# A change to a kernel

A Trainium2 kernel in raw Bass. Each change is traced through the code before it is run; then its result is given, and at the end why.

## The inputs

The reference program's inputs, by name, type and shape:

~~~text
x: float32 [3125, 64]
src: int32 [100000]
dst: int32 [100000]
edge_attr_32: float32 [100000, 32]
edge_attr_64: float32 [100000, 64]
edge_attr_9: float32 [100000, 9]
edge_weight: float32 [100000]
L0_gnn_Wq: float32 [64, 128]
L0_gnn_Cqk: float32 [64, 9, 128]
L0_gnn_Cv: float32 [64, 9, 128]
L0_gnn_k_w1: float32 [64, 64]
L0_gnn_k_b1: float32 [64]
L0_gnn_k_w2: float32 [64, 128]
L0_gnn_k_b2: float32 [128]
L0_gnn_v_w1: float32 [64, 64]
L0_gnn_v_b1: float32 [64]
L0_gnn_v_w2: float32 [64, 128]
L0_gnn_v_b2: float32 [128]
L0_gnn_W_out: float32 [128, 64]
L0_gnn_W_self: float32 [64, 64]
L0_gnn_gamma: float32 [64]
L0_gnn_beta: float32 [64]
L1_gnn_W_w: float32 [64, 64]
L1_gnn_W_b: float32 [64]
L1_gnn_attn_w: float32 [128, 4]
L1_gnn_attn_b: float32 [4]
L1_gnn_decay_rate: float32 [1]
L1_gnn_proj_w: float32 [256, 64]
L1_gnn_proj_b: float32 [64]
L1_gnn_ln_g: float32 [64]
L1_gnn_ln_b: float32 [64]
L2_gnn_W1: float32 [3, 64, 64]
L2_gnn_W2: float32 [3, 64, 64]
L2_gnn_gamma: float32 [3, 64]
L2_gnn_beta: float32 [3, 64]
L2_gnn_eps: float32 [3]
L3_gnn_W_msg1: float32 [160, 128]
L3_gnn_b_msg1: float32 [128]
L3_gnn_g_msg: float32 [128]
L3_gnn_be_msg: float32 [128]
L3_gnn_W_msg2: float32 [128, 128]
L3_gnn_b_msg2: float32 [128]
L3_gnn_W_upd1: float32 [192, 128]
L3_gnn_b_upd1: float32 [128]
L3_gnn_g_upd: float32 [128]
L3_gnn_be_upd: float32 [128]
L3_gnn_W_upd2: float32 [128, 64]
L3_gnn_b_upd2: float32 [64]
~~~

## The kernel

This version passes the check below. Parts that the changes do not touch are left out, as marked.

~~~python
from contextlib import ExitStack
import numpy as np
import concourse.bass as bass
from concourse import mybir
F32 = mybir.dt.float32
I32 = mybir.dt.int32
ALU = mybir.AluOpType
ACT = mybir.ActivationFunctionType
AX_X = mybir.AxisListType.X
P = 128
N, D, E = 3125, 64, 100000
NB = 25
# ... lines 13 to 15 left out
CH = SC // P
T = 2 * -(-E // (2 * SC))
# ... lines 18 to 21 left out
HEADS0, DH0 = 8, 16
HEADS1 = 4
S9 = 9
ZPAIRS = (S9 + 1) // 2
W0 = P + HEADS0
# ... lines 27 to 34 left out
    def at(self, n):
        return n + self.base
    def passed(self, n):
        self.base += n
def known_ge(t, k):
    return t >= k if isinstance(t, int) else True
def known_lt(t, k):
    return t < k if isinstance(t, int) else True
def run_steps(eng, body, steps, before=0, after=0, first=4):
# ... lines 44 to 50 left out
def build(nc, a, out):
    with ExitStack() as top:
# ... lines 53 to 56 left out
        rows0 = dram("rows0", (EP + 1, W0))
# ... lines 58 to 64 left out
        def sb(ctx, name, shape, dt=F32):
            return ctx.enter_context(nc.sbuf_tensor(name, shape, dt))
        bank = [top.enter_context(nc.psum_tensor(f"bank{i}", [P, 512], F32)) for i in range(8)]
# ... lines 68 to 72 left out
        ident = sb(top, "ident", [P, P])
# ... lines 74 to 125 left out
        def turn(jobs):
# ... lines 127 to 132 left out
            with nc.Block() as block:
                @block.tensor
                def _(pe):
                    for k, (src, dst, w, back, g, n) in enumerate(work):
                        if k >= 2:
                            pe.wait_ge(emptied.h, emptied.at(k - 1))
                        for j in range(n):
                            if back:
                                mm = nc.tensor.transpose(bank[k % 2][:, j * w:(j + 1) * w],
                                                         src[:, (g + j) * P:(g + j + 1) * P], ident[0:w, 0:w])
                            else:
                                mm = nc.tensor.transpose(bank[k % 2][0:w, j * P:(j + 1) * P],
                                                         src[:, g + j, :], ident[:])
                        mm.then_inc(turned.h, 1)
# ... lines 147 to 157 left out
        def product_T(terms, m, dst, func=ACT.Copy):
            made, emptied = S("turned"), S("emptied")
            cuts = [(c, min(512, NP - c)) for c in range(0, NP, 512)]
            with nc.Block() as block:
                @block.tensor
                def _(pe):
                    for k, (c, n) in enumerate(cuts):
                        if k >= 2:
                            pe.wait_ge(emptied.h, emptied.at(k - 1))
                        for j, (lhsT, rhs) in enumerate(terms):
                            mm = nc.tensor.matmul(bank[k % 2][0:m, 0:n], lhsT, rhs[:, c:c + n],
                                                  start=(j == 0), stop=(j == len(terms) - 1))
                        mm.then_inc(made.h, 1)
# ... lines 171 to 177 left out
        def product_rows(terms, w, dst, bias=None):
# ... lines 179 to 181 left out
            with nc.Block() as block:
                @block.tensor
                def _(pe):
                    for k, (g, n) in enumerate(cuts):
                        if k >= 2:
                            pe.wait_ge(emptied.h, emptied.at(k - 1))
                        for b in range(n):
                            for j, (tform, weights) in enumerate(terms):
                                mm = nc.tensor.matmul(bank[k % 2][:, b * w:(b + 1) * w],
                                                      tform[:, (g + b) * P:(g + b + 1) * P], weights,
                                                      start=(j == 0), stop=(j == len(terms) - 1))
                        mm.then_inc(made.h, 1)
# ... lines 194 to 264 left out
        def prepare():
            ZW = EP * D // P // 16
            with ExitStack() as ctx:
# ... lines 268 to 278 left out
                before = sb(ctx, "before", [P, 2, NB])
# ... lines 280 to 287 left out
                load_all([(ident[:], a["ident"]), (xn[:], node_rows(a["x"], D)),
# ... lines 289 to 293 left out
                with nc.Block() as block:
# ... lines 295 to 354 left out
                        chain(dve, nc.vector.tensor_scalar(flag[:], edge[:, 0, :], float(HALF), None, ALU.is_lt))
                        chain(dve, nc.vector.tensor_tensor(crosses[:], flag[:], flag2[:], ALU.mult))
                    @block.scalar
                    def _(act):
                        act.wait_ge(made.h, made.at(1))
                        nc.scalar.activation(stat[2][:, 0:1], stat[0][:, 0:1], ACT.Exp, scale=-1.0).then_inc(expd.h, 1)
                        act.wait_ge(expd.h, expd.at(1))
                        nc.scalar.activation(stat[1][:, 0:1], stat[2][:, 0:1], ACT.Ln, bias=1.0).then_inc(expd.h, 1)
                        act.wait_ge(made.h, made.at(2))
                        nc.scalar.activation(ew[:], ew[:], ACT.Exp).then_inc(expd.h, 1)
                    @block.sync
                    def _(sp):
                        sp.wait_ge(zeroed.h, zeroed.at(1))
                        for k in range(16):
                            sp.dma_start(dst_first[0:EP, :].rearrange("(k p c) d -> k p (c d)", k=16, p=P)[k],
                                         zero[:]).then_inc(sent.h, 16)
                        sp.wait_ge(made.h, made.at(1))
                        row = lambda d: d.rearrange("(p c) -> p c", c=NC_)
                        sp.dma_start(row(keep_mul), same[:]).then_inc(sent.h, 16)
                        sp.dma_start(row(reset_add), reset[:]).then_inc(sent.h, 16)
                        sp.dma_start(rows0[EP:EP + 1, :], zero[0:1, 0:W0]).then_inc(sent.h, 16)
                        sp.dma_start(rows1[EP:EP + 1, :], zero[0:1, 0:W1]).then_inc(sent.h, 16)
                        sp.dma_start(rows2[HALF:HALF + 1, :], zero[0:1, 0:2 * D]).then_inc(sent.h, 16)
                        sp.dma_start(rows3[EP:EP + 1, :], zero[0:1, 0:HID]).then_inc(sent.h, 16)
                        sp.wait_ge(expd.h, expd.at(3))
                        sp.dma_start(row(decay_row), ew[:]).then_inc(sent.h, 16)
                        sp.wait_ge(sent.h, sent.at(16 * 23))
                made.passed(2)
                expd.passed(3)
                rd.passed(32 * NB)
                sent.passed(16 * 23)
                zeroed.passed(1)
                counted.passed(1)
                iota.passed(1)
        def gather_step(pool, t, par, i, what, steps, idx_in, slots_free, gathered):
            if not (known_ge(t, 0) and known_lt(t, steps)):
                return
            pool.wait_ge(idx_in[par].h, idx_in[par].at((i + 1) * 16))
            if known_ge(t, 2):
                for sem in slots_free:
                    pool.wait_ge(sem.h, sem.at(t - 1))
            nc.gpsimd.sem_inc(S("pool_turn").h, 1)
            for dst, table, index in what(par):
                nc.gpsimd.indirect_dma_start(out=dst, out_offset=None, in_=table,
                                             in_offset=bass.IndirectOffsetOnAxis(ap=index, axis=0)
                                             ).then_inc(gathered[par].h, 16)
        def edges(d, t):
            return d[bass.ds(t * SC, SC)]
        def layer0_edges():
            with ExitStack() as ctx:
                ck = sb(ctx, "ck", [P, ZPAIRS, P])
                cv = sb(ctx, "cv", [P, ZPAIRS, P])
                w1 = sb(ctx, "w1", [D, 2 * D])
                b1 = sb(ctx, "b1", [P, 1])
# ... lines 409 to 415 stand in the diff
                ef = sb(ctx, "ef", [D, 2, SC])
                sh = sb(ctx, "sh", [P, 2, ZPAIRS, SC])
                z = sb(ctx, "z", [P, 2, ZPAIRS, SC])
                rst = sb(ctx, "rst", [P, 2, SC])
                hid = sb(ctx, "hid", [P, 2, SC])
                wk = sb(ctx, "wk", [P, SC])
                wv = sb(ctx, "wv", [P, SC])
                kw = sb(ctx, "kw", [P, SC])
                qk = sb(ctx, "qk", [P, SC])
                val = sb(ctx, "val", [P, 2, SC])
                mx = sb(ctx, "mx", [P, 2, SC + 1])
                arg = sb(ctx, "arg", [P, 2, 2 * SC])
                pd = sb(ctx, "pd", [P, 2, 2 * SC])
                pv = sb(ctx, "pv", [P, SC])
                num = sb(ctx, "num", [P, 2, SC])
                den = sb(ctx, "den", [P, 2, SC])
                o = sb(ctx, "o", [P, 2, CH, W0])
                pairs = [(ck[0:D, j, :], a["Cqk"][2 * j]) for j in range(ZPAIRS)]
                pairs += [(ck[D:P, j, :], a["Cqk"][2 * j + 1]) for j in range(ZPAIRS - 1)]
                pairs += [(cv[0:D, j, :], a["Cv"][2 * j]) for j in range(ZPAIRS)]
                pairs += [(cv[D:P, j, :], a["Cv"][2 * j + 1]) for j in range(ZPAIRS - 1)]
# ... lines 437 to 443 stand in the diff
                gathered, stored = ([S(f"{n}{j}") for j in range(2)] for n in ("gathered", "stored"))
                xT, qT, h_ps, hid_ok, wk_ps, wk_ok, wv_ps, wv_ok = (S(n) for n in (
                    "xT", "qT", "h_ps", "hid_ok", "wk_ps", "wk_ok", "wv_ps", "wv_ok"))
                z_ok, k_ps, v_ps, kw_ok, qk_ok, s_ps, mx_ok, arg_ok = (S(n) for n in (
                    "z_ok", "k_ps", "v_ps", "kw_ok", "qk_ok", "s_ps", "mx_ok", "arg_ok"))
                pd_ok, val_ok, pv_ok, scanned, o_ps, o_ok, tmp_ok, sub_ok = (S(n) for n in (
                    "pd_ok", "val_ok", "pv_ok", "scanned", "o_ps", "o_ok", "tmp_ok", "sub_ok"))
                def gathers(par):
                    for j in range(CH):
                        yield gx[:, par, j, :], tab_dup, idx[:, par, j:j + 1]
                    for j in range(CH):
                        yield gq[:, par, j, :], tab_q, idx[:, par, CH + j:CH + j + 1]
                with nc.Block() as block:
                    @block.sync
                    def _(sp):
                        def body(t, par, i):
                            if known_lt(t, T):
                                if known_ge(t, 2):
                                    sp.wait_ge(gathered[par].h, gathered[par].at(i * (16 * 2 * CH)))
                                sp.dma_start(idx[:, par, :], a["idx"][bass.ds(t, 1)].rearrange("t p j -> p (t j)")).then_inc(idx_in[par].h, 16)
                                if known_ge(t, 2):
                                    sp.wait_ge(h_ps.h, h_ps.at(t - 1))
                                sp.dma_start(ef[:, par, :], a["ef"][:, bass.ds(t * SC, SC)]).then_inc(ef_in[par].h, 16)
                                if known_ge(t, 2):
                                    sp.wait_ge(z_ok.h, z_ok.at(t - 1))
                                sp.dma_start(sh[0:D, par, :, :], a["sh"][0:S9:2, bass.ds(t * SC, SC)].partition_broadcast(D)).then_inc(sh_in[par].h, 16)
                                sp.dma_start(sh[D:P, par, 0:ZPAIRS - 1, :], a["sh"][1:S9:2, bass.ds(t * SC, SC)].partition_broadcast(D)).then_inc(sh_in[par].h, 16)
                                if known_ge(t, 2):
                                    sp.wait_ge(arg_ok.h, arg_ok.at(t - 1))
                                sp.dma_start(rst[:, par, :], edges(reset_add, t).partition_broadcast(P)).then_inc(rst_in[par].h, 16)
                            if known_ge(t, 3):
                                u = t - 3
                                sp.wait_ge(o_ok.h, o_ok.at(u + 1))
                                sp.dma_start(rows0[bass.ds(u * SC, SC), :].rearrange("(c p) w -> p c w", p=P),
                                             o[:, 1 - par, :, :]).then_inc(stored[1 - par].h, 16)
                        run_steps(sp, body, T, after=3)
                        for j in range(2):
                            sp.wait_ge(stored[j].h, stored[j].at(16 * T2))
                    @block.gpsimd
                    def _(pool):
                        run_steps(pool, lambda t, par, i: gather_step(pool, t, par, i, gathers, T, idx_in, (xT, qT), gathered), T)
                    @block.tensor
                    def _(pe):
                        def heads_in(t, par, i):
                            pe.wait_ge(ef_in[par].h, ef_in[par].at((i + 1) * 16))
                            if known_ge(t, 1):
                                pe.wait_ge(hid_ok.h, hid_ok.at(t))
                            nc.tensor.matmul(bH[:], w1[:], ef[:, par, :], start=True, stop=True).then_inc(h_ps.h, 1)
                            pe.wait_ge(gathered[par].h, gathered[par].at((i + 1) * (16 * 2 * CH)))
                            if known_ge(t, 1):
                                pe.wait_ge(z_ok.h, z_ok.at(t))
                            for c in range(CH):
                                mm = nc.tensor.transpose(bX[:, c * P:(c + 1) * P], gx[:, par, c, :], ident[:])
                            mm.then_inc(xT.h, 1)
                        def queries_in(t, par, i):
                            if known_ge(t, 1):
                                pe.wait_ge(qk_ok.h, qk_ok.at(t))
# ... lines 501 to 512 stand in the diff
                            if mid:
                                pe.wait_ge(hid_ok.h, hid_ok.at(t + 1))
                                if isinstance(t, int) and t == 1:
                                    pe.wait_ge(wv_ok.h, wv_ok.at(1))
                                if known_ge(t, 2):
                                    pe.wait_ge(o_ok.h, o_ok.at(t - 1))
                                nc.tensor.matmul(bW[:], w2[0:D, :], hid[0:D, par, :], start=True, stop=True).then_inc(wk_ps.h, 1)
                            if known_lt(t, T - 1):
                                heads_in(*nxt)
                            if mid:
                                pe.wait_ge(wk_ok.h, wk_ok.at(t + 1))
                                nc.tensor.matmul(bW[:], w2[D:P, :], hid[D:P, par, :], start=True, stop=True).then_inc(wv_ps.h, 1)
# ... lines 525 to 538 stand in the diff
                                    pe.wait_ge(o_ok.h, o_ok.at(t - 1))
                                if mid:
                                    pe.wait_ge(wv_ok.h, wv_ok.at(t + 1))
# ... lines 542 to 550 stand in the diff
                    @block.scalar
                    def _(act):
                        def body(t, par, i):
                            mid = known_ge(t, 0) and known_lt(t, T)
                            if mid:
                                act.wait_ge(wk_ps.h, wk_ps.at(t + 1))
                                if known_ge(t, 1):
                                    act.wait_ge(kw_ok.h, kw_ok.at(t))
                                nc.scalar.activation(wk[:], bW[:], ACT.Identity, bias=b2[:, 0:1]).then_inc(wk_ok.h, 1)
                            if known_lt(t, T - 1):
                                act.wait_ge(h_ps.h, h_ps.at(t + 2))
                                if known_ge(t, 1):
                                    act.wait_ge(wv_ps.h, wv_ps.at(t))
                                nc.scalar.activation(hid[:, 1 - par, :], bH[:], ACT.Relu, bias=b1[:]).then_inc(hid_ok.h, 1)
                            if mid:
                                act.wait_ge(wv_ps.h, wv_ps.at(t + 1))
                                if known_ge(t, 1):
                                    act.wait_ge(val_ok.h, val_ok.at(t))
                                nc.scalar.activation(wv[:], bW[:], ACT.Identity, bias=b2[:, 1:2]).then_inc(wv_ok.h, 1)
                            if known_ge(t, 1):
                                act.wait_ge(o_ps.h, o_ps.at(t))
# ... lines 572 to 578 stand in the diff
                                if known_ge(t, 2):
                                    act.wait_ge(scanned.h, scanned.at(2 * (t - 1)))
                                nc.scalar.activation(pd[:, par, :], arg[:, par, :], ACT.Exp).then_inc(pd_ok.h, 1)
                        run_steps(act, body, T, before=1, after=1)
                    @block.vector
                    def _(dve):
                        nc.vector.memset(mx[:, 1, :], -BIG).then_inc(tmp_ok.h, 1)
                        nc.vector.memset(num[:, 1, :], 0.0).then_inc(tmp_ok.h, 1)
                        nc.vector.memset(den[:, 1, :], 0.0).then_inc(tmp_ok.h, 1)
                        dve.wait_ge(tmp_ok.h, tmp_ok.at(3))
                        tmp_ok.passed(3)
                        def body(t, par, i):
                            old = 1 - par
                            mid = known_ge(t, 0) and known_lt(t, T)
                            if known_lt(t, T - 1):
                                dve.wait_ge(xT.h, xT.at(t + 2))
                                dve.wait_ge(sh_in[old].h, sh_in[old].at((i + par + 1) * 32))
                                if known_ge(t, 1):
                                    dve.wait_ge(v_ps.h, v_ps.at(t))
                                nc.vector.tensor_tensor(z[:, old, 0:ZPAIRS - 1, :], bX[:].unsqueeze(1).to_broadcast([P, ZPAIRS - 1, SC]),
# ... lines 599 to 613 stand in the diff
                                if known_ge(t, 3):
                                    dve.wait_ge(o_ps.h, o_ps.at(t - 2))
                                nc.vector.tensor_tensor_scan(den[:, old, :], pd[:, old, SC:2 * SC], pd[:, old, 0:SC],
                                                             den[:, par, SC - 1:SC], ALU.mult, ALU.add).then_inc(scanned.h, 1)
                                dve.wait_ge(pv_ok.h, pv_ok.at(t))
# ... lines 619 to 627 stand in the diff
                                nc.vector.tensor_tensor_scan(mx[:, par, 1:SC + 1], rst[:, par, :], bS[:],
                                                             mx[:, old, SC:SC + 1], ALU.add, ALU.max).then_inc(mx_ok.h, 1)
                                dve.wait_ge(mx_ok.h, mx_ok.at(t + 1))
                                nc.vector.tensor_tensor(arg[:, par, SC:2 * SC], mx[:, par, 0:SC], rst[:, par, :], ALU.add).then_inc(sub_ok.h, 1)
                                nc.vector.tensor_tensor(arg[:, par, 0:SC], bS[:], mx[:, par, 1:SC + 1], ALU.subtract)
# ... lines 633 to 638 stand in the diff
                        s[j].passed(n * T2)
                for s in (xT, qT, h_ps, hid_ok, wk_ps, wk_ok, wv_ps, wv_ok, z_ok, k_ps, v_ps, kw_ok, qk_ok, s_ps,
                          mx_ok, arg_ok, pd_ok, val_ok, pv_ok, o_ps, o_ok, sub_ok):
                    s.passed(T)
                scanned.passed(2 * T)
        def layer1_edges():
            with ExitStack() as ctx:
                aw = sb(ctx, "aw", [P, HEADS1])
                lw = sb(ctx, "lw", [P, P])
                ab = sb(ctx, "ab", [P, 1])
                pick = sb(ctx, "pick1", [P, HEADS1])
                spread = sb(ctx, "spread1", [P, 2, P])
                idx = sb(ctx, "idx1", [P, 2, 2 * CH], I32)
                gx = sb(ctx, "gx1", [P, 2, CH, 2 * D])
                pair = sb(ctx, "pair1", [P, 2, SC])
                xs = sb(ctx, "xs1", [P, 2, SC])
                rst = sb(ctx, "rst1", [P, 2, SC])
                dec = sb(ctx, "dec1", [P, 2, SC])
                lr = sb(ctx, "lr1", [P, SC])
                sc = sb(ctx, "sc1", [P, SC])
                mx = sb(ctx, "mx1", [P, 2, SC + 1])
                arg = sb(ctx, "arg1", [P, 2, 2 * SC])
                pd = sb(ctx, "pd1", [P, 2, 2 * SC])
                pv = sb(ctx, "pv1", [P, 2, SC])
                num = sb(ctx, "num1", [P, 2, 2, SC])
                den = sb(ctx, "den1", [P, 2, SC])
                o = sb(ctx, "o1", [P, 2, CH, W1])
                load_all([(aw[0:D, :], a["attn_w"][D:2 * D, :]), (aw[D:P, :], a["attn_w"][0:D, :]), (pick[:], a["pick1"]),
                          (spread[:], a["spread1"].rearrange("r (g m) -> r g m", g=2))]
                         + [(ab[32 * h:32 * (h + 1), :], a["attn_b"][h:h + 1].partition_broadcast(32)) for h in range(HEADS1)])
                bA, bL, bP0, bD0, bP1, bD1, bO0, bO1 = bank
                idx_in, rst_in, dec_in, gathered, stored = ([S(f"{n}{j}") for j in range(2)] for n in (
                    "idx_in", "rst_in", "feat_in", "gathered", "stored"))
                aT, pair_ok, xs_ok, l_ps, lr_ok, sc_ok, mx_ok, sub_ok, arg_ok = (S(n) for n in (
                    "xT", "hid_ok", "wk_ok", "s_ps", "wv_ok", "kw_ok", "mx_ok", "sub_ok", "arg_ok"))
                pd_ok, f_ps, pv_ok, den_ok, scanned, o_ps, o_ok, tmp_ok = (S(n) for n in (
                    "pd_ok", "k_ps", "pv_ok", "qk_ok", "scanned", "o_ps", "o_ok", "tmp_ok"))
                def gathers(par):
                    for j in range(CH):
                        yield gx[:, par, j, D:2 * D], tab_row, idx[:, par, j:j + 1]
                    for j in range(CH):
                        yield gx[:, par, j, 0:D], tab_row, idx[:, par, CH + j:CH + j + 1]
                with nc.Block() as block:
                    @block.sync
                    def _(sp):
                        def body(t, par, i):
                            if known_lt(t, T):
                                if known_ge(t, 2):
                                    sp.wait_ge(gathered[par].h, gathered[par].at(i * (32 * CH)))
                                sp.dma_start(idx[:, par, :], a["idx"][bass.ds(t, 1)].rearrange("t p j -> p (t j)")).then_inc(idx_in[par].h, 16)
                                if known_ge(t, 2):
                                    sp.wait_ge(lr_ok.h, lr_ok.at(t - 1))
                                sp.dma_start(dec[:, par, :], edges(decay_row, t).partition_broadcast(P)).then_inc(dec_in[par].h, 16)
                                if known_ge(t, 2):
                                    sp.wait_ge(sub_ok.h, sub_ok.at(t - 1))
# ... lines 694 to 706 left out
                    def _(pe):
                        pe.wait_ge(tmp_ok.h, tmp_ok.at(1))
                        def turn_in(t, par, i):
# ... lines 710 to 712 left out
                            for c in range(CH):
                                mm = nc.tensor.transpose(bA[:, c * P:(c + 1) * P], gx[:, par, c, :], ident[:])
                            mm.then_inc(aT.h, 1)
                        def body(t, par, i):
# ... lines 717 to 724 left out
                            if known_ge(t, 1) and known_lt(t, T + 1):
# ... lines 726 to 728 left out
                                for g, bp, bd in ((0, bP0, bD0), (1, bP1, bD1)):
                                    nc.tensor.matmul(bp[:], spread[:, g, :], pd[:, old, 0:SC], start=True, stop=True)
                                    mm = nc.tensor.matmul(bd[:], spread[:, g, :], pd[:, old, SC:2 * SC], start=True, stop=True)
                                mm.then_inc(f_ps.h, 1)
                            if known_lt(t, T - 1):
                                turn_in(t + 1, old, i + par)
                            if known_ge(t, 2):
# ... lines 736 to 741 left out
                                for c in range(CH):
                                    nc.tensor.matmul(bL[:, c * HEADS1:(c + 1) * HEADS1], den[:, par, c * P:(c + 1) * P], pick[:],
                                                     start=True, stop=True)
                                for g, b in ((0, bO0), (1, bO1)):
                                    for c in range(CH):
                                        mm = nc.tensor.transpose(b[:, c * P:(c + 1) * P], num[:, par, g, c * P:(c + 1) * P], ident[:])
                                mm.then_inc(o_ps.h, 1)
                        run_steps(pe, body, T, before=1, after=2)
                    @block.scalar
                    def _(act):
                        def body(t, par, i):
                            mid = known_ge(t, 0) and known_lt(t, T)
                            if mid:
# ... lines 755 to 773 left out
                            if mid:
                                act.wait_ge(arg_ok.h, arg_ok.at(t + 1))
# ... lines 776 to 781 left out
                    def _(dve):
# ... lines 783 to 787 left out
                        nc.vector.memset(den[:, 1], 0.0).then_inc(tmp_ok.h, 1)
                        dve.wait_ge(tmp_ok.h, tmp_ok.at(4))
                        def body(t, par, i):
                            old = 1 - par
                            if known_ge(t, 1):
# ... lines 793 to 795 left out
                                nc.vector.tensor_tensor_scan(den[:, old, :], pd[:, old, SC:2 * SC], pd[:, old, 0:SC],
                                                             den[:, par, SC - 1:SC], ALU.mult, ALU.add).then_inc(den_ok.h, 1)
                            if known_ge(t, 0) and known_lt(t, T):
# ... lines 799 to 814 left out
                                nc.vector.tensor_tensor(arg[:, par, SC:2 * SC], arg[:, par, SC:2 * SC], mx[:, par, 1:SC + 1],
                                                        ALU.subtract).then_inc(arg_ok.h, 1)
# ... lines 817 to 831 left out
                for s in (aT, pair_ok, xs_ok, l_ps, lr_ok, sc_ok, mx_ok, sub_ok, arg_ok, pd_ok, f_ps, pv_ok, den_ok, o_ps, o_ok):
                    s.passed(T)
                scanned.passed(2 * T)
        def layer2_edges(layer):
            with ExitStack() as ctx:
# ... lines 837 to 848 left out
                with nc.Block() as block:
# ... lines 850 to 872 left out
                    def _(pe):
                        def body(t, par, i):
                            if known_lt(t, T2):
# ... lines 876 to 878 left out
                                for c in range(CH):
                                    mm = nc.tensor.transpose(bank[par][:, c * P:(c + 1) * P], gx[:, par, c, :], ident[:])
                                mm.then_inc(xT.h, 1)
                            if known_ge(t, 1):
# ... lines 883 to 885 left out
                                for c in range(CH):
                                    mm = nc.tensor.transpose(bank[3 - par][:, c * P:(c + 1) * P], sums[:, 1 - par, c * P:(c + 1) * P], ident[:])
                                mm.then_inc(o_ps.h, 1)
# ... lines 889 to 918 left out
        def layer3_edges():
            EF = 32
            with ExitStack() as ctx:
# ... lines 922 to 956 left out
                aT, src_ok, dst_ok, h_ps, sq_ok, ssum_ok, var_ok, rstd_ok, nrm_ok = (S(n) for n in (
                    "xT", "hid_ok", "z_ok", "h_ps", "wk_ok", "v_ps", "wv_ok", "pd_ok", "kw_ok"))
                t_ps, si_ok, scanned, o_ps, o_ok = (S(n) for n in ("k_ps", "pv_ok", "scanned", "o_ps", "o_ok"))
# ... lines 960 to 962 left out
                with nc.Block() as block:
# ... lines 964 to 1014 left out
                    def _(pe):
                        def body(t, par, i):
                            old = 1 - par
                            if known_lt(t, T - 1):
# ... lines 1019 to 1023 left out
                                for c in range(CH):
                                    mm = nc.tensor.transpose(bA[old][:, c * P:(c + 1) * P], gx[:, old, c, :], ident[:])
                                mm.then_inc(aT.h, 1)
                            if known_ge(t, 2) and known_lt(t, T + 2):
# ... lines 1028 to 1030 left out
                                for c in range(CH):
                                    mm = nc.tensor.transpose(bT[par][:, c * P:(c + 1) * P], nrm[:, par, c * P:(c + 1) * P], ident[:])
                                mm.then_inc(t_ps.h, 1)
                            if known_ge(t, 0) and known_lt(t, T):
# ... lines 1035 to 1039 left out
                                for c in range(CH):
                                    cut_c = slice(c * P, (c + 1) * P)
                                    nc.tensor.matmul(bH[par][:, cut_c], pair[:, par, cut_c], wab[:], start=True, stop=False)
                                    mm = nc.tensor.matmul(bH[par][:, cut_c], ea[:, par, cut_c], wc[:], start=False, stop=True)
                                mm.then_inc(h_ps.h, 1)
                            if known_ge(t, 3):
# ... lines 1046 to 1048 left out
                                for c in range(CH):
                                    mm = nc.tensor.transpose(bO[old][:, c * P:(c + 1) * P], sums[:, old, c * P:(c + 1) * P], ident[:])
                                mm.then_inc(o_ps.h, 1)
# ... lines 1052 to 1138 left out
        with ExitStack() as ctx:
            g0 = sb(ctx, "g0", [P, NB, W0])
            rden = sb(ctx, "rden0", [P, NB, HEADS0])
# ... lines 1142 to 1151 left out
            vector_step(
                lambda: nc.vector.tensor_scalar(rden[:], g0[:, :, P:W0], 1e-16, None, ALU.add),
                lambda: nc.vector.reciprocal(rden[:], rden[:]),
                *[(lambda h=h: nc.vector.tensor_tensor(
                    upd[:, :, h * DH0:(h + 1) * DH0], g0[:, :, h * DH0:(h + 1) * DH0],
                    rden[:, :, h:h + 1].to_broadcast([P, NB, DH0]), ALU.mult)) for h in range(HEADS0)])
# ... lines 1158 to 1235 left out
                product_T([(w12[:, 3 + layer, :], uT[:])], D, zT[:], ACT.Relu)
                batch_norm(zT[:], gb[:, layer:layer + 1], gb[:, 3 + layer:4 + layer], uT[:], hT[:])
                turn([(uT[:], hn[:], D, True)])
            vector_step(lambda: nc.vector.tensor_tensor(xn[:], xn[:], hn[:], ALU.add))
        pre_norm()
        turn([(hn[:], hT[:], D, False)])
        store_tables([(node_rows(tab_row, D), hn[:])])
        put_first_rows(hn)
        layer3_edges()
        with ExitStack() as ctx:
            g3 = sb(ctx, "g3", [P, NB, HID])
            gT = sb(ctx, "gT3", [P, NP])
            agg = sb(ctx, "agg3", [P, NB, HID])
            wm2 = sb(ctx, "wm2", [HID, HID])
            wu1a = sb(ctx, "wu1a", [D, HID])
            wu1b = sb(ctx, "wu1b", [HID, HID])
            wu2 = sb(ctx, "wu2", [HID, D])
            rows = sb(ctx, "brow3", [P, 4, HID])
            b_u2 = sb(ctx, "b_u2", [P, D])
            load_all([(wm2[:], a["W_msg2"]), (wu1a[:], a["W_upd1"][0:D, :]), (wu1b[:], a["W_upd1"][D:D + HID, :]),
                      (wu2[:], a["W_upd2"]), (b_u2[:], a["b_upd2"].partition_broadcast(P))]
                     + [(rows[:, k, :], a[n].partition_broadcast(P)) for k, n in enumerate(("b_msg2", "b_upd1", "g_upd", "be_upd"))])
            read_rows([(rows3, last_row, g3)])
            turn([(g3[:], gT[:], P, False)])
            product_rows([(gT[:], wm2[:])], HID, agg[:])
            row = lambda k: rows[:, k, :].unsqueeze(1).to_broadcast([P, NB, HID])
            vector_step(
                lambda: nc.vector.tensor_tensor(g3[:], row(0), degree[:].unsqueeze(2).to_broadcast([P, NB, HID]), ALU.mult),
                lambda: nc.vector.tensor_tensor(agg[:], agg[:], g3[:], ALU.add))
            turn([(agg[:], gT[:], P, False)])
            product_rows([(hT[:], wu1a[:]), (gT[:], wu1b[:])], HID, agg[:], bias=rows[:, 1, :])
            rs_sem, sd_sem = S("var_ready"), S("root_ready")
            with nc.Block() as block:
                @block.vector
                def _(dve):
                    norm_rows(dve, agg[:], HID, g3[:], tmp_n[:], rs_sem, sd_sem)
                    chain(dve, nc.vector.tensor_tensor(g3[:], g3[:], row(2), ALU.mult))
                    nc.vector.tensor_tensor(g3[:], g3[:], row(3), ALU.add).then_inc(rs_sem.h, 1)
                    dve.wait_ge(sd_sem.h, sd_sem.at(2))
                    chain(dve, nc.vector.tensor_scalar(tmp_n[:], tmp_n[:], 1.0, None, ALU.add))
                    chain(dve, nc.vector.reciprocal(tmp_n[:], tmp_n[:]))
                    chain(dve, nc.vector.tensor_tensor(agg[:], g3[:], tmp_n[:], ALU.mult))
                @block.scalar
                def _(act):
                    root(act, rs_sem, sd_sem)
                    act.wait_ge(rs_sem.h, rs_sem.at(2))
                    nc.scalar.activation(tmp_n[:], g3[:], ACT.Exp, scale=-1.0).then_inc(sd_sem.h, 1)
            rs_sem.passed(2)
            sd_sem.passed(2)
            turn([(agg[:], gT[:], P, False)])
            product_rows([(gT[:], wu2[:])], D, tmp_n[:, :, 0:D], bias=b_u2[:])
            vector_step(
                lambda: nc.vector.tensor_tensor(hn[:], hn[:], tmp_n[:, :, 0:D], ALU.add),
                lambda: nc.vector.tensor_tensor(xn[:], xn[:], hn[:], ALU.add))
            store_tables([(out.rearrange("(p b) w -> p b w", b=NB), xn[0:PV])])
def constants():
    p = np.arange(P)
    headsum = (p[:, None] // DH0 == p[None, :] // DH0).astype(np.float32)
    pick0 = (p[:, None] == DH0 * np.arange(HEADS0)[None, :]).astype(np.float32)
    pick1 = (p[:, None] == 32 * np.arange(HEADS1)[None, :]).astype(np.float32)
    spread1 = (p[:, None] == 32 * (np.arange(2 * P)[None, :] // D)).astype(np.float32)
    return {"ident": np.eye(P, dtype=np.float32), "headsum": headsum, "pick0": pick0, "pick1": pick1, "spread1": spread1,
            "mean_w": np.full((P, HID), 1.0 / HID, np.float32)}
def lay_out(i):
    c = np.ascontiguousarray
    pad_e = EP - E
    src = np.pad(np.asarray(i["src"]), (0, pad_e))
    dst = np.pad(np.asarray(i["dst"]), (0, pad_e), constant_values=N)
    by_step = lambda v, steps: v.reshape(steps, CH, P).transpose(0, 2, 1)
    before = np.concatenate([np.full(1, -1, dst.dtype), dst[:-1]])
    col = lambda n: c(np.asarray(i[n]).reshape(-1, 1))
    wide = lambda n: c(np.pad(np.asarray(i[n]), ((0, pad_e), (0, 0))).T)
    return {
        "x": np.pad(np.asarray(i["x"]), ((0, NP - N), (0, 0))),
        "idx": c(np.concatenate([by_step(src, T), by_step(dst, T)], axis=2)),
        "idx_halves": c(np.concatenate([by_step(src[:HALF], T2), by_step(src[HALF:], T2)], axis=2)),
        "dst_rows": np.concatenate([dst, np.full(P, 2 * NP, dst.dtype)]).reshape(NC_ + 1, P),
        "chunk_last": c(dst[P - 1::P]),
        "dst_now": dst.reshape(P, NC_), "dst_before": before.reshape(P, NC_),
        "edge_weight": np.pad(np.asarray(i["edge_weight"]), (0, pad_e)).reshape(P, NC_),
        "ef": wide("edge_attr_64"), "sh": wide("edge_attr_9"), "ea": wide("edge_attr_32"),
        "Wq": c(i["L0_gnn_Wq"]), "Cqk": c(np.asarray(i["L0_gnn_Cqk"]).transpose(1, 0, 2)),
        "Cv": c(np.asarray(i["L0_gnn_Cv"]).transpose(1, 0, 2)),
        "k_w1": c(i["L0_gnn_k_w1"]), "v_w1": c(i["L0_gnn_v_w1"]), "k_w2": c(i["L0_gnn_k_w2"]), "v_w2": c(i["L0_gnn_v_w2"]),
        "k_b1": col("L0_gnn_k_b1"), "v_b1": col("L0_gnn_v_b1"), "k_b2": col("L0_gnn_k_b2"), "v_b2": col("L0_gnn_v_b2"),
        "W_out": c(i["L0_gnn_W_out"]), "W_self": c(i["L0_gnn_W_self"]),
        "gamma0": col("L0_gnn_gamma"), "beta0": col("L0_gnn_beta"),
        "W_w": c(i["L1_gnn_W_w"]), "W_b": c(i["L1_gnn_W_b"]), "attn_w": c(i["L1_gnn_attn_w"]), "attn_b": c(i["L1_gnn_attn_b"]),
        "decay_rate": c(i["L1_gnn_decay_rate"]),
        "proj_w": c(np.asarray(i["L1_gnn_proj_w"]).reshape(D, HEADS1, D).transpose(1, 0, 2)).reshape(HEADS1 * D, D),
        "proj_b": c(i["L1_gnn_proj_b"]), "ln_g": c(i["L1_gnn_ln_g"]), "ln_b": c(i["L1_gnn_ln_b"]),
        "W1T": c(np.asarray(i["L2_gnn_W1"]).transpose(0, 2, 1)), "W2T": c(np.asarray(i["L2_gnn_W2"]).transpose(0, 2, 1)),
        "gamma2": c(np.asarray(i["L2_gnn_gamma"]).T), "beta2": c(np.asarray(i["L2_gnn_beta"]).T), "eps2": c(i["L2_gnn_eps"]),
        "W_msg1": c(i["L3_gnn_W_msg1"]), "b_msg1": np.asarray(i["L3_gnn_b_msg1"]).reshape(1, HID), "g_msg": col("L3_gnn_g_msg"), "be_msg": col("L3_gnn_be_msg"),
        "W_msg2": c(i["L3_gnn_W_msg2"]), "b_msg2": c(i["L3_gnn_b_msg2"]),
        "W_upd1": c(i["L3_gnn_W_upd1"]), "b_upd1": c(i["L3_gnn_b_upd1"]), "g_upd": c(i["L3_gnn_g_upd"]),
        "be_upd": c(i["L3_gnn_be_upd"]), "W_upd2": c(i["L3_gnn_W_upd2"]), "b_upd2": c(i["L3_gnn_b_upd2"]),
    }
def kernel(**inputs):
    import concourse.bacc as bacc
    from concourse.bass_utils import run_bass_kernel_spmd as run
    nc = bacc.Bacc("TRN2", target_bir_lowering=False, num_devices=1)
    arrays, aps = {}, {}
    for name, value in {**lay_out(inputs), **constants()}.items():
        value = np.ascontiguousarray(value)
        arrays[f"in_{name}"] = value
        aps[name] = nc.dram_tensor(f"in_{name}", value.shape, mybir.dt.from_np(value.dtype), kind="ExternalInput").ap()
    out = nc.dram_tensor("out_0", (N, D), F32, kind="ExternalOutput").ap()
    build(nc, aps, out)
    return run(nc, [arrays], core_ids=[0]).results[0]["out_0"]
~~~

## The check

Each version is built for the chip and then run in the instruction-level simulator with its race detector on. The run must end, and the outputs must be finite and agree with the reference within bounds. A version can fail by a data race, a semaphore race, a deadlock, NaN or inf, wrong values, a read of memory that it has not written, or a refusal by the build. The simulator fills memory that was never written with NaN and refuses most reads of bytes that still belong to an earlier tile. The race detector takes semaphore waits and drains, with what follows from them, as order. Queue order serves between TensorE's matmuls and transposes, except in the row-tile case below; on another engine it does not order a compute instruction's write after an earlier compute instruction's read, whatever the distance. It also counts as data races, when nothing orders them, two engines on one PSUM bank and 32-partition quadrant, reads included; two matmuls from different row tiles of one tiling mode into one bank and quadrant; and two Pool instructions in which different Q7 cores both read or both write the same 16 partitions, the cores being counted from each operand's start partition. A wait on an engine's compute instruction covers its earlier compute instructions. Most reads of SBUF or PSUM bytes last written under another tensor's name are refused, padding included.

## Change 1, to the kernel above

~~~diff
--- before.py
+++ after.py
@@ -409,7 +409,6 @@
                 w2 = sb(ctx, "w2", [P, P])
                 b2 = sb(ctx, "b2", [P, 2])
                 headsum = sb(ctx, "headsum", [P, P])
-                pick = sb(ctx, "pick", [P, HEADS0])
                 idx = sb(ctx, "idx", [P, 2, 2 * CH], I32)
                 gx = sb(ctx, "gx", [P, 2, CH, 2 * D])
                 gq = sb(ctx, "gq", [P, 2, CH, P])
@@ -437,7 +436,7 @@
                 pairs += [(w1[:, 0:D], a["k_w1"]), (w1[:, D:2 * D], a["v_w1"]), (b1[0:D, :], a["k_b1"]),
                           (b1[D:P, :], a["v_b1"]), (w2[0:D, :], a["k_w2"]), (w2[D:P, :], a["v_w2"]),
                           (b2[:, 0:1], a["k_b2"]), (b2[:, 1:2], a["v_b2"]),
-                          (headsum[:], a["headsum"]), (pick[:], a["pick0"])]
+                          (headsum[:], a["headsum"])]
                 load_all(pairs)
                 bX, bQ, bH, bW, bK, bV, bS, bO = bank
                 idx_in, ef_in, sh_in, rst_in = ([S(f"{n}{j}") for j in range(2)] for n in ("idx_in", "feat_in", "sh_in", "rst_in"))
@@ -501,12 +500,12 @@
                             for c in range(CH):
                                 mm = nc.tensor.transpose(bQ[:, c * P:(c + 1) * P], gq[:, par, c, :], ident[:])
                             mm.then_inc(qT.h, 1)
-                        def contract(bankx, coef, par, done):
-                            for j in range(ZPAIRS):
+                        def contract(bankx, coef, par, pairs_of):
+                            for j in pairs_of:
                                 n = P if j < ZPAIRS - 1 else D
                                 mm = nc.tensor.matmul(bankx[:], coef[0:n, j, :], z[0:n, par, j, :],
                                                       start=(j == 0), stop=(j == ZPAIRS - 1))
-                            mm.then_inc(done.h, 1)
+                            return mm
                         def body(t, par, i):
                             nxt = (t + 1, 1 - par, i + par)
                             mid = known_ge(t, 0) and known_lt(t, T)
@@ -525,14 +524,7 @@
                                 pe.wait_ge(z_ok.h, z_ok.at(t + 1))
                                 if known_ge(t, 1):
                                     pe.wait_ge(kw_ok.h, kw_ok.at(t))
-                                contract(bK, ck, par, k_ps)
-                                if known_ge(t, 1):
-                                    pe.wait_ge(val_ok.h, val_ok.at(t))
-                                contract(bV, cv, par, v_ps)
-                                pe.wait_ge(qk_ok.h, qk_ok.at(t + 1))
-                                if known_ge(t, 1):
-                                    pe.wait_ge(arg_ok.h, arg_ok.at(t))
-                                nc.tensor.matmul(bS[:], headsum[:], qk[:], start=True, stop=True).then_inc(s_ps.h, 1)
+                                contract(bK, ck, par, range(ZPAIRS)).then_inc(k_ps.h, 1)
                             if known_ge(t, 1):
                                 pe.wait_ge(scanned.h, scanned.at(2 * t))
                                 if known_ge(t, 2):
@@ -542,9 +534,17 @@
                                 for c in range(CH):
                                     nc.tensor.transpose(bO[:, c * P:(c + 1) * P], num[:, 1 - par, c * P:(c + 1) * P], ident[:])
                                 for c in range(CH):
-                                    mm = nc.tensor.matmul(bW[:, c * HEADS0:(c + 1) * HEADS0], den[:, 1 - par, c * P:(c + 1) * P],
-                                                          pick[:], start=True, stop=True)
+                                    mm = nc.tensor.transpose(bW[:, c * P:(c + 1) * P], den[:, 1 - par, c * P:(c + 1) * P], ident[:])
                                 mm.then_inc(o_ps.h, 1)
+                            if mid:
+                                if known_ge(t, 1):
+                                    pe.wait_ge(val_ok.h, val_ok.at(t))
+                                contract(bV, cv, par, range(2))
+                                pe.wait_ge(qk_ok.h, qk_ok.at(t + 1))
+                                if known_ge(t, 1):
+                                    pe.wait_ge(arg_ok.h, arg_ok.at(t))
+                                nc.tensor.matmul(bS[:], headsum[:], qk[:], start=True, stop=True).then_inc(s_ps.h, 1)
+                                contract(bV, cv, par, range(2, ZPAIRS)).then_inc(v_ps.h, 1)
                             if known_lt(t, T - 1):
                                 queries_in(*nxt)
                         run_steps(pe, body, T, before=1, after=1)
@@ -572,7 +572,7 @@
                                 if known_ge(t, 3):
                                     act.wait_ge(stored[1 - par].h, stored[1 - par].at((i - 1 + par) * 16))
                                 nc.scalar.activation(o[:, 1 - par, :, 0:P], bO[:].rearrange("p (c w) -> p c w", w=P), ACT.Copy)
-                                nc.scalar.activation(o[:, 1 - par, :, P:W0], bW[:, 0:CH * HEADS0].rearrange("p (c w) -> p c w", w=HEADS0),
+                                nc.scalar.activation(o[:, 1 - par, :, P:W0], bW[:].rearrange("p (c h r) -> p c h r", c=CH, h=HEADS0)[:, :, :, 0],
                                                      ACT.Copy).then_inc(o_ok.h, 1)
                             if mid:
                                 act.wait_ge(arg_ok.h, arg_ok.at(t + 1))
@@ -599,15 +599,6 @@
                                                         sh[:, old, 0:ZPAIRS - 1, :], ALU.mult)
                                 nc.vector.tensor_tensor(z[0:D, old, ZPAIRS - 1, :], bX[0:D, :], sh[0:D, old, ZPAIRS - 1, :],
                                                         ALU.mult).then_inc(z_ok.h, 1)
-                            if mid:
-                                dve.wait_ge(k_ps.h, k_ps.at(t + 1))
-                                dve.wait_ge(wk_ok.h, wk_ok.at(t + 1))
-                                nc.vector.tensor_tensor(kw[:], wk[:], bK[:], ALU.mult).then_inc(kw_ok.h, 1)
-                                dve.wait_ge(kw_ok.h, kw_ok.at(t + 1))
-                                dve.wait_ge(qT.h, qT.at(t + 1))
-                                if known_ge(t, 1):
-                                    dve.wait_ge(s_ps.h, s_ps.at(t))
-                                nc.vector.tensor_tensor(qk[:], kw[:], bQ[:], ALU.mult).then_inc(qk_ok.h, 1)
                             if known_ge(t, 1):
                                 dve.wait_ge(pd_ok.h, pd_ok.at(t))
                                 nc.vector.tensor_tensor(pv[:], pd[:, old, 0:SC], val[:, old, :], ALU.mult).then_inc(pv_ok.h, 1)
@@ -619,9 +610,14 @@
                                 nc.vector.tensor_tensor_scan(num[:, old, :], pd[:, old, SC:2 * SC], pv[:],
                                                              num[:, par, SC - 1:SC], ALU.mult, ALU.add).then_inc(scanned.h, 1)
                             if mid:
-                                dve.wait_ge(v_ps.h, v_ps.at(t + 1))
-                                dve.wait_ge(wv_ok.h, wv_ok.at(t + 1))
-                                nc.vector.tensor_tensor(val[:, par, :], wv[:], bV[:], ALU.mult).then_inc(val_ok.h, 1)
+                                dve.wait_ge(k_ps.h, k_ps.at(t + 1))
+                                dve.wait_ge(wk_ok.h, wk_ok.at(t + 1))
+                                nc.vector.tensor_tensor(kw[:], wk[:], bK[:], ALU.mult).then_inc(kw_ok.h, 1)
+                                dve.wait_ge(kw_ok.h, kw_ok.at(t + 1))
+                                dve.wait_ge(qT.h, qT.at(t + 1))
+                                if known_ge(t, 1):
+                                    dve.wait_ge(s_ps.h, s_ps.at(t))
+                                nc.vector.tensor_tensor(qk[:], kw[:], bQ[:], ALU.mult).then_inc(qk_ok.h, 1)
                                 dve.wait_ge(s_ps.h, s_ps.at(t + 1))
                                 dve.wait_ge(rst_in[par].h, rst_in[par].at((i + 1) * 16))
                                 nc.vector.tensor_copy(mx[:, par, 0:1], mx[:, old, SC:SC + 1])
@@ -633,6 +629,9 @@
                                 dve.wait_ge(sub_ok.h, sub_ok.at(t + 1))
                                 nc.vector.tensor_tensor(arg[:, par, SC:2 * SC], arg[:, par, SC:2 * SC], mx[:, par, 1:SC + 1],
                                                         ALU.subtract).then_inc(arg_ok.h, 1)
+                                dve.wait_ge(v_ps.h, v_ps.at(t + 1))
+                                dve.wait_ge(wv_ok.h, wv_ok.at(t + 1))
+                                nc.vector.tensor_tensor(val[:, par, :], wv[:], bV[:], ALU.mult).then_inc(val_ok.h, 1)
                         run_steps(dve, body, T, before=1, after=1)
                 for j in range(2):
                     for s, n in ((idx_in, 16), (ef_in, 16), (sh_in, 32), (rst_in, 16), (gathered, 32 * CH), (stored, 16)):
~~~

### Trace

1. The diff, in order.
 - Hunk 1 drops the SBUF tensor `pick`. Hunk 2 drops its load.
 - Hunk 3: `contract` takes a range of pairs and returns `mm` instead of incrementing.
 - Hunk 4: in the PE body only the bK contraction stays before the output section. Hunk 5 makes the den product a transpose into all of bW. After it come bV pairs 0 and 1, the bS matmul with `s_ps`, then bV pairs 2 to 4 with `v_ps`.
 - Hunk 6: ScalarE reads bW at stride 16 into `o[..., P:W0]`.
 - Hunks 7 and 8: VectorE's kw and qk move behind the scans, and the old place of val is emptied.
 - Hunk 9: val, with its waits on `v_ps` and `wv_ok`, becomes the last instruction of the body.

2. Shapes of hunks 5 and 6. bO is filled by CH blocks of P and read with w=P, so CH=4 and SC=512. The den transposes write `bW[:, c*128:(c+1)*128]`, which is 2 KiB per partition, one bank. Column c*128+m of bW holds den row m. The view `(c h r)` with c=4, h=8 gives r=16 and keeps r=0, hence rows 0, 16, ..., 112. `pick0` marks `p == DH0 * h`, the same rows. The output is [P,4,8] on both sides and ScalarE may read PSUM. `ident` is [P,P] fp32 and is already loaded. Legal, and equal in value.

3. Does anything in layer 0 still read `pick`? Its only printed reader was the removed matmul. Layer 1 makes its own `pick1`. Closed.

4. Split accumulation in bV: does the bS matmul between the halves disturb it? Pair 0 has start, pairs 1 to 4 do not. By the Trainium skill's PSUM page, a first_mm clears bits only over the bank of its output, and bS is another bank. Pairs 2 to 4 therefore still add. The bV group starts behind `val_ok.at(t)`, so the earlier reader is done. Closed.

5. bW across engines. At t=0, wk is written, then wv behind `wk_ok.at(1)`. At t=1, wk waits `wv_ok.at(1)`, wv waits `wk_ok.at(2)`, and the den transposes wait `wv_ok.at(2)`. At t=2, wk waits `o_ok.at(1)`, the increment of the new strided read. At t=T, `mid` is false, and the transposes wait `o_ok.at(T-1)`, which follows every earlier ScalarE read of bW. Closed by those waits.

6. Deadlock, middle trip t=5.
 - PE: bK needs `z_ok.at(6)` and `kw_ok.at(5)`, both from VectorE body 4. The output section needs `scanned.at(10)` and `wv_ok.at(6)`.
 - VectorE body 5 reaches scan 10 after `xT.at(7)`, `v_ps.at(5)`, `pd_ok.at(5)` and `o_ps.at(3)`. PE has issued all of its share by then; xT 7 comes from `heads_in(6)`, earlier in PE body 5.
 - ScalarE's wv needs `val_ok.at(5)`, from VectorE body 4, which needs `v_ps.at(5)`, from PE body 4.
 - PE then needs `qk_ok.at(6)`. VectorE gets there with `k_ps.at(6)`, `qT.at(6)` (PE body 4) and `s_ps.at(5)`.
 - At t=0 the output section is skipped. At t=T only scans and outputs remain. No cycle.

7. z slots. VectorE at t overwrites `z[:, old]`, read by PE contractions of step t-1. The wait is `v_ps.at(t)`, now on the last TensorE instruction of those contractions, and it covers bK as well. Closed.

8. kw and qk moved. kw at t overwrites what qk of t-1 read. VectorE body t-1 waited `s_ps.at(t)`, which PE gave after `qk_ok.at(t)`. Closed. qk at t overwrites what PE read for bS, and `s_ps.at(t)` precedes it. bQ's refill in `queries_in(t+1)` waits `qk_ok.at(t+1)`. Closed.

9. pv. `pv[:]` is rewritten at t after the num scan of t-1 read it. In body t-1 the wait `kw_ok.at(t)` now stands after that scan and covers it. Closed. The den and num carries of body t-1 are covered by the same wait.

10. bS: the matmul waits `arg_ok.at(t)`, later than VectorE's subtract and scan reads. Closed.

11. val, the instruction that went to the end of the body. Body t-1 ends with
 `nc.vector.tensor_tensor(val[:, par, :], wv[:], bV[:], ALU.mult).then_inc(val_ok.h, 1)`.
 Body t reads the same slot as `old`:
 `nc.vector.tensor_tensor(pv[:], pd[:, old, 0:SC], val[:, old, :], ALU.mult)`.
 Which wait lies between write and read? Before the change, val was followed in its own body by VectorE waits on `mx_ok` and `sub_ok`, both raised by later VectorE instructions, so they covered val. Now no VectorE instruction follows val in the body.

12. The waits in body 1 before pv, for val of body 0 (`val_ok` = 1), t=1:
 - `xT.at(3)`: PE `heads_in(2)` in body 1. PE has waited there on hid_ok 2, wv_ok 1, ef_in, gathered and z_ok 2. Its wait `val_ok.at(1)` comes later in body 1, behind the output section.
 - `sh_in[old]`: SP's load for step 2 waits z_ok 1 and earlier items, no val_ok.
 - `v_ps.at(1)`: given by PE before val could run.
 - `pd_ok.at(1)`: ScalarE body 0, behind `arg_ok.at(1)`. `arg_ok` is incremented by the instruction in front of val. ScalarE waits `val_ok.at(1)` only in body 1, before wv, after that exp.
 None carries val's completion.

13. Could the two z instructions in between serve as order? The Trainium skill's VectorE page says the drain between operations does not make a same-engine read-after-write safe. It also reports that one intervening operation removed the stale read in measurement. The check, however, takes waits and drains as order, and z's `z_ok` is not waited on by VectorE before pv. At t=T even z is absent: `known_lt(t, T - 1)` is false, so val of T-1 is followed directly by pv with only `pd_ok.at(T)` between, which is satisfied by an exp preceded by arg_ok T. The adjacent case is plainly unordered.

14. Remaining hazards on val and wv. The overwrite of `val[:, par]` at t follows pv's read in body t-1, covered by `pv_ok.at(t-1)`. ScalarE's rewrite of wv waits `val_ok.at(t)`. Both close. pd's rewrite waits `scanned.at(2 * (t - 1))`, after the scans of body t-1. Closed.

15. Weighing. Arithmetic, banks, PE accumulation and progress hold. One fault stands: VectorE reads `val[:, old, :]` with no wait covering VectorE's write of it at the end of the previous body. It appears from t=1 on every schedule, since no chain of waits orders the pair. The expected first failure is a data race on SBUF tensor `val`. The doubt left is whether the detector passes a VectorE read after an earlier write of its own queue.

Verdict before the run: it fails with a data race (chance of passing: 6 in 100).

### Result

The version failed with a data race.

~~~text
RaceCondition: Single-core race (core 0)
READ(val) without proper synchronization with prior op WRITE(val) which is DVE instruction #217, but this READ is only synchronized with DVE instructions through #216.
Prior Instruction I-1841 : DVE TensorTensor wait:S[wv_ok]>=1 out=[dt.float32@val_set:[[1024, 128], [1, 512]]] in=[dt.float32@wv_set:[[512, 128], [1, 512]], dt.float32@bank5_set:[[512, 128], [1, 512]]] op=AluOpType.mult  update:S[val_ok]++1
Current Instruction I-1848 : DVE TensorTensor wait:S[pd_ok]>=1 out=[dt.float32@pv_set:[[512, 128], [1, 512]]] in=[dt.float32@pd_set:[[2048, 128], [1, 512]], dt.float32@val_set:[[1024, 128], [1, 512]]] op=AluOpType.mult  update:S[pv_ok]++1
~~~

## Trying a fix

Step 11 found this fault. WRITE(val), DVE #217 with `wv_ok>=1`, is val in body 0; READ(val) with `pd_ok>=1` is pv in body 1. Order reaches only #216. A wait on `val_ok` directly before pv is missing; there it also serves body T.

~~~diff
--- before.py
+++ after.py
@@ -602,4 +602,5 @@
                             if known_ge(t, 1):
                                 dve.wait_ge(pd_ok.h, pd_ok.at(t))
+                                dve.wait_ge(val_ok.h, val_ok.at(t))
                                 nc.vector.tensor_tensor(pv[:], pd[:, old, 0:SC], val[:, old, :], ALU.mult).then_inc(pv_ok.h, 1)
                                 if known_ge(t, 3):
~~~

`val_ok` rises once per body, so `val_ok.at(t)` means that val of body t-1 has finished. VectorE issued that instruction earlier, so the wait closes no cycle, and the next increment comes behind it. Counts and space stay the same. The carries, `kw`, `qk` and `mx` have waits of their own. What remains is a second fault that the early stop hid, perhaps in bank bW or in the strided read. Chance of passing: 91 in 100.

The patched version passed the check.

The run confirms that the added wait on `val_ok` removes the race and that no further fault shows in the simulator; the patched version was not run on a chip. It is a cure, a direct wait on the very write that the read needs, and every part of the change stays. A wait for `val_ok.at(t + 1)` at the end of the body, behind val, would also order the pair, but earlier than pv needs it.

## Why change 1 failed

The rule comes from the check: waits and drains are order, and position in the VectorE queue does not order a read after a write. In the passing kernel val stood before the max scan, and the later VectorE waits on `mx_ok` and `sub_ok` in the same body covered it.

Harm on a chip is unclear, not run. The Trainium skill's VectorE page reports stale reads without a semaphore between consecutive operations, and none with one operation between. Here the two z products usually intervene, but in bodies T-1 and T they do not. There only the wait for Exp stands between val and pv, and it does not order them.

The trace in hindsight. The forecast before the first run was right. Steps 11 and 12 decided it: val at the end of the body, then each wait before pv traced back, ending at `arg_ok`. The doubt in step 15, whether the detector passes a VectorE read after its own queue's write, is settled: it does not. The patched version keeps the transposes into bW, the split bV group and the new body order, and passed, so the simulator met no fault in what steps 2 to 10 and 14 examined.

To carry over. When a software-pipelined VectorE instruction moves to the end of its body, check that some wait or drain before the next body's read covers that very instruction. A wait whose chain starts at the instruction before it does not.
